# A change to a kernel

A Trainium2 kernel in raw Bass. Each change is traced through the code before it is run; then its result is given, and at the end why.

## The inputs

From the reference program:

~~~python
kernel_name = 'mk_prb_d1_jaxref_r8_c1e1c4'
~~~

The reference program's inputs, by name, type and shape:

~~~text
L0_attn_x: float32 [4, 512, 128]
L0_attn_Wq: float32 [128, 128]
L0_attn_Wk: float32 [128, 128]
L0_attn_Wv: float32 [128, 128]
L0_attn_Wo: float32 [128, 128]
L0_attn_W_down_kv: float32 [128, 32]
L0_attn_W_up_k: float32 [32, 128]
L0_attn_W_up_v: float32 [32, 128]
L0_ffn_Wr: float32 [8, 128]
L0_ffn_br: float32 [8]
L0_ffn_W1: float32 [8, 512, 128]
L0_ffn_b1: float32 [8, 512]
L0_ffn_W2: float32 [8, 128, 512]
L0_ffn_b2: float32 [8, 128]
L0_ffn_ln_w: float32 [128]
L0_ffn_ln_b: float32 [128]
~~~

## The kernel

This version passes the check below. Parts that the changes do not touch are left out, as marked.

~~~python
import concourse.bass as bass
# ... lines 2 to 7 stand in the diff
P = 128
B, S, D = 4, 512, 128
HEADS, HD = 16, 8
LATENT = 32
EXPERTS, F = 8, 512
QT = S // P
TILES = B * QT
PAIRS = B * HEADS
FC = F // P
# ... lines 17 to 33 stand in the diff
        wlatT_sb = sb("wlatT_sb", [LATENT, D])
        wrec_sb = sb("wrec_sb", [D, 2, D])
        wr_sb = sb("wr_sb", [EXPERTS, D])
        wrT_sb = sb("wrT_sb", [D, EXPERTS])
        rows_sb = sb("rows_sb", [1, EXPERTS + 2 * D])
        rows_bc = sb("rows_bc", [P, EXPERTS + 2 * D])
        ones_row = sb("ones_row", [1, P])
# ... lines 41 to 51 stand in the diff
        std = sb("std", [P, TILES])
        rstd = sb("rstd", [P, TILES])
        newton = sb("newton", [P, 3, TILES])
        logits = sb("logits", [P, TILES, EXPERTS])
        rank = sb("rank", [P, TILES, EXPERTS])
        first = sb("first", [P, TILES, EXPERTS])
        second = sb("second", [P, TILES, EXPERTS])
# ... lines 59 to 83 stand in the diff
        x_in = [sem(f"x_in{b}") for b in range(B)]
# ... lines 85 to 91 stand in the diff
        xnT_psum, xnT_ready = sem("xnT_psum"), sem("xnT_ready")
        wT_psum, wT_ready = sem("wT_psum"), sem("wT_ready")
        proj_psum, qk_ready, v_ready, logits_ready = (
            sem(n) for n in ("proj_psum", "qk_ready", "v_ready", "logits_ready"))
        gap_ready, gap_exp = sem("gap_ready"), sem("gap_exp")
        scores_ready, scores_read, max_ready, probs_ready = (
            sem(n) for n in ("scores_ready", "scores_read", "max_ready", "probs_ready"))
        probsT_psum, probsT_ready, attn_psum, attn_read = (
# ... lines 100 to 114 stand in the diff
                sp.dma_start(x_sb[:, b * QT:(b + 1) * QT, :],
                             x[b].rearrange("(t p) d -> p t d", p=P)).then_inc(x_in[b], 16)
            for dst, src in ((ident[:], identity), (wk_sb[:], wk), (wv_sb[:], wv), (wq_sb[:], wq),
                             (wdown_sb[:], w_down), (wup_sb[:, 0, :], w_up_k), (wup_sb[:, 1, :], w_up_v),
                             (wr_sb[:], w_router), (wo_sb[:], wo),
# ... lines 120 to 154 stand in the diff
            nc.tensor.matmul(ps[:, 1, 0:EXPERTS + 2 * D], ones_row[:], rows_sb[:], start=True, stop=True).then_inc(prep_psum, 1)
            pe.wait_ge(kv_sum, 1)
            nc.tensor.transpose(ps[:, 2, 0:D], wk_sb[:], ident[:]).then_inc(prep_psum, 1)
# ... lines 158 to 164 stand in the diff
                pe.wait_ge(xn_ready, (b + 1) * QT)
# ... lines 166 to 171 stand in the diff
                if b:
# ... lines 173 to 179 stand in the diff
                    nc.tensor.matmul(ps[:, 6, t * D:(t + 1) * D], tile, wrec_sb[:, 1, :], start=True, stop=True)
                for t in range(QT):
# ... lines 182 to 190 stand in the diff
                    last = nc.tensor.transpose(ps[:, g % 4, c * P:(c + 1) * P],
                                               src[:, (g % EXPERTS) * FC + c, :], ident[:])
                last.then_inc(wT_psum, 1)
# ... lines 194 to 230 stand in the diff
            last.then_inc(cwT_psum, 1)
            pe.wait_ge(cwT_ready, 1)
            for g in range(4):
                for t in range(4):
                    last = nc.tensor.matmul(ps[:, g, t * D:(t + 1) * D], cwT[:, g * 4 + t, :], b2_sb[:], start=True, stop=True)
            last.then_inc(bias_psum, 1)
            pe.wait_ge(acc_ready, 1)
            with pe.Fori(0, B) as b:
                for e in range(EXPERTS):
                    for c in range(FC):
                        pe.wait_ge(hidden_ready, b * (EXPERTS * FC) + max(e - 1, 0) * FC + (c + 1 if e else 0))
                        nc.tensor.matmul(ps[:, c, :], w1T[:, e * FC + c, :], xnT[:, bass.ds(b * S, S)],
                                         start=True, stop=True).then_inc(hidden_psum, 1)
                    pe.wait_ge(hidden_ready, b * (EXPERTS * FC) + (e + 1) * FC)
                    pe.wait_ge(y_read, b * EXPERTS + max(e - 1, 0))
                    for c in range(FC):
                        for t in range(QT):
                            last = nc.tensor.matmul(ps[:, 4 + e % 2, t * D:(t + 1) * D],
                                                    hidden[:, e % 2, c, t * P:(t + 1) * P], w2T[:, e * FC + c, :],
                                                    start=(c == 0 and t == 0), stop=(c == FC - 1 and t == QT - 1),
                                                    skip_group_check=True)
                    last.then_inc(y_psum, 1)
# ... lines 253 to 259 stand in the diff
                pe.wait_ge(attnT_ready, b + 1)
                for t in range(QT):
                    last = nc.tensor.matmul(ps[:, 4 + b, t * D:(t + 1) * D], attnT[:, b * QT + t, :], wo_sb[:],
                                            start=True, stop=True)
                last.then_inc(wo_psum, 1)
        @block.scalar
        def _(act):
            act.wait_ge(var_ready, 1)
            nc.scalar.activation(std[:], newton[:, 0, :], ACT.Sqrt).then_inc(std_ready, 1)
            for b in range(B):
                act.wait_ge(xnT_psum, b + 1)
                nc.scalar.copy(xnT[:, b * S:(b + 1) * S], ps[:, b, :]).then_inc(xnT_ready, 1)
# ... lines 272 to 279 stand in the diff
                nc.scalar.copy(dst[:, (g % EXPERTS) * FC:(g % EXPERTS + 1) * FC, :],
# ... lines 281 to 295 stand in the diff
                    for c in range(FC):
                        act.wait_ge(hidden_psum, b * (EXPERTS * FC) + (e * FC + c + 1))
                        nc.scalar.activation(hidden[:, e % 2, c, :], ps[:, c, :], ACT.Gelu,
                                             bias=b1T_sb[:, e * FC + c:e * FC + c + 1]).then_inc(hidden_ready, 1)
            for b in range(B):
                act.wait_ge(attnT_psum, b + 1)
                nc.scalar.copy(attnT[:, b * QT:(b + 1) * QT, :], ps[:, b, :].rearrange("p (t f) -> p t f", t=QT)).then_inc(attnT_ready, 1)
            act.wait_ge(z_var, 1)
            nc.scalar.activation(std[:], newton[:, 0, :], ACT.Sqrt).then_inc(z_std, 1)
# ... lines 305 to 314 stand in the diff
                v.wait_ge(done, 1)
                then(nc.vector.reciprocal(rstd[:], std[:]))
                then(nc.vector.tensor_tensor(newton[:, 2, :], rstd[:], rstd[:], ALU.mult))
                then(nc.vector.tensor_tensor(newton[:, 2, :], newton[:, 2, :], newton[:, 0, :], ALU.mult))
# ... lines 319 to 324 stand in the diff
            for b in range(B):
                v.wait_ge(x_in[b], 16)
                for t in range(b * QT, (b + 1) * QT):
                    last = nc.vector.bn_stats(stats[:, t, :], x_sb[:, t, :])
            then(last)
            for t in range(TILES):
                last = nc.vector.bn_aggr(mv[:, t, :], stats[:, t, :])
            then(last)
            refine_rstd(mv[:, :, 1], 1e-5, None, var_ready, std_ready)
# ... lines 334 to 341 stand in the diff
            v.wait_ge(prep_psum, 2)
            nc.vector.tensor_copy(rows_bc[:], ps[:, 1, 0:EXPERTS + 2 * D]).then_inc(prep_copied, 1)
            v.wait_ge(prep_psum, 3)
            nc.vector.tensor_copy(wkvT_sb[:], ps[:, 2, 0:D]).then_inc(prep_copied, 1)
# ... lines 346 to 359 stand in the diff
                then(nc.vector.tensor_reduce(largest, values, AX.X, ALU.max))
                then(nc.vector.tensor_tensor(pick[:], values, largest.unsqueeze(2).to_broadcast([P, TILES, EXPERTS]), ALU.is_equal))
                then(nc.vector.tensor_tensor(pick[:], pick[:], rank[:], ALU.mult))
# ... lines 363 to 367 left out
            nc.vector.tensor_tensor(top[:, 4, :], top[:, 1, :], top[:, 0, :], ALU.subtract).then_inc(gap_ready, 1)
            v.wait_ge(gap_exp, 1)
            then(nc.vector.tensor_scalar(top[:, 6, :], top[:, 5, :], 1.0, None, ALU.add))
            then(nc.vector.reciprocal(top[:, 6, :], top[:, 6, :]))
            then(nc.vector.tensor_tensor(top[:, 7, :], top[:, 5, :], top[:, 6, :], ALU.mult))
# ... lines 373 to 403 stand in the diff
            v.wait_ge(acc_ready, 1)
            with v.Fori(0, B) as b:
                for e in range(EXPERTS):
                    v.wait_ge(y_psum, b * EXPERTS + (e + 1))
                    v.wait_ge(y_read, b * EXPERTS + e)
                    for t in range(QT):
                        tile = acc[:, bass.ds(b * QT + t, 1), :]
                        last = nc.vector.scalar_tensor_tensor(
                            tile, ps[:, 4 + e % 2, t * D:(t + 1) * D], cw[:, bass.ds(b * QT + t, 1), e], tile,
                            ALU.mult, ALU.add)
                    last.then_inc(y_read, 1)
            v.wait_ge(y_read, B * EXPERTS)
            for t in range(TILES):
                last = nc.vector.bn_stats(stats[:, t, :], acc[:, t, :])
            then(last)
            for t in range(TILES):
                last = nc.vector.bn_aggr(mv[:, t, :], stats[:, t, :])
            then(last)
            refine_rstd(mv[:, :, 1], 1e-12, None, z_var, z_std)
            for t in range(TILES):
                last = nc.vector.tensor_scalar(z[:, t, :], acc[:, t, :], mv[:, t, 0:1], rstd[:, t:t + 1],
                                               ALU.subtract, ALU.mult)
            then(last)
# ... lines 427 to 433 stand in the diff
                                        ALU.add).then_inc(out_ready, 1)
NAMES = ["L0_attn_x", "L0_attn_Wq", "L0_attn_Wk", "L0_attn_Wv", "L0_attn_Wo", "L0_attn_W_down_kv",
         "L0_attn_W_up_k", "L0_attn_W_up_v", "L0_ffn_Wr", "L0_ffn_br", "L0_ffn_W1", "L0_ffn_b1",
         "L0_ffn_W2", "L0_ffn_b2", "L0_ffn_ln_w", "L0_ffn_ln_b"]
def kernel(**inputs):
# ... lines 439 to 441 left out
    nc = bacc.Bacc("TRN2", target_bir_lowering=False, num_devices=1)
# ... lines 443 to 449 stand in the diff
    result = run_bass_kernel_spmd(nc, [arrays], core_ids=[0])
    return result.results[0]["out"]
~~~

## The check

Each version is built for the chip and then run in the instruction-level simulator with its race detector on. The run must end, and the outputs must be finite and agree with the reference within bounds. A version can fail by a data race, a semaphore race, a deadlock, NaN or inf, wrong values, a read of memory that it has not written, or a refusal by the build. The simulator fills memory that was never written with NaN and refuses most reads of bytes that still belong to an earlier tile. The race detector takes semaphore waits and drains, with what follows from them, as order. Queue order serves between TensorE's matmuls and transposes, except in the row-tile case below; on another engine it does not order a compute instruction's write after an earlier compute instruction's read, whatever the distance. It also counts as data races, when nothing orders them, two engines on one PSUM bank and 32-partition quadrant, reads included; two matmuls from different row tiles of one tiling mode into one bank and quadrant; and two Pool instructions in which different Q7 cores both read or both write the same 16 partitions, the cores being counted from each operand's start partition. A wait on an engine's compute instruction covers its earlier compute instructions. Most reads of SBUF or PSUM bytes last written under another tensor's name are refused, padding included.

## Change 1, to the kernel above

~~~diff
--- before.py
+++ after.py
@@ -2,6 +2,8 @@
 from concourse import mybir
 from contextlib import ExitStack
 fp32 = mybir.dt.float32
+bf16 = mybir.dt.bfloat16
+i32 = mybir.dt.int32
 ALU = mybir.AluOpType
 ACT = mybir.ActivationFunctionType
 AX = mybir.AxisListType
@@ -17,17 +19,26 @@
 CLAMP = 10000.0
 SCALE = 1.0 / (float(D) ** 0.5 + 1e-8)
 SLOTS = 2
+SAFE = 64.0
+GROUP = 4
+GROUPS = PAIRS // GROUP
+UNITS = 2 * PAIRS
+QUADS = UNITS // GROUP
+PARTS = 3
+PRODUCTS = [(0, 0), (0, 1), (1, 0), (0, 2), (2, 0), (1, 1)]
+VW = HD + 1
 def build(nc, x, wq, wk, wv, wo, w_down, w_up_k, w_up_v, w_router, b_router, w1, b1, w2, b2, ln_w, ln_b,
-          decay, identity, out):
+          decay, identity, fold, mend, head_ones, out):
     with ExitStack() as ctx:
         def sb(name, shape, dt=fp32):
             return ctx.enter_context(nc.sbuf_tensor(name, shape, dt))
         def sem(name):
             return ctx.enter_context(nc.semaphore(name))
         x_sb = sb("x_sb", [P, TILES, D])
-        xn = sb("xn", [P, TILES, D])
+        xn = x_sb
         xnT = sb("xnT", [D, TILES * P])
         wq_sb, wk_sb, wv_sb, wo_sb = (sb(n, [D, D]) for n in ("wq_sb", "wk_sb", "wv_sb", "wo_sb"))
+        wq_cols = sb("wq_cols", [D, D])
         wdown_sb = sb("wdown_sb", [D, LATENT])
         wup_sb = sb("wup_sb", [LATENT, 2, D])
         wkvT_sb = sb("wkvT_sb", [D, D])
@@ -41,11 +52,11 @@
         b1_sb = sb("b1_sb", [EXPERTS * FC, P])
         b1T_sb = sb("b1T_sb", [P, EXPERTS * FC])
         b2_sb = sb("b2_sb", [EXPERTS, D])
-        w1_sb = sb("w1_sb", [P, EXPERTS * FC, D])
-        w2_sb = sb("w2_sb", [D, EXPERTS * FC, P])
+        w_raw = sb("w_raw", [P, 2, EXPERTS * FC, P])
+        w1_sb, w2_sb = w_raw[:, 0], w_raw[:, 1]
+        probs_fast = w_raw[:].rearrange("p a b c -> p (a b c)").rearrange("p (q g n) -> p q g n", q=2, g=GROUP)
         w1T = sb("w1T", [D, EXPERTS * FC, P])
         w2T = sb("w2T", [P, EXPERTS * FC, D])
-        decay_sb = sb("decay_sb", [P, QT, S])
         ident = sb("ident", [P, P])
         stats = sb("stats", [P, TILES, 6])
         mv = sb("mv", [P, TILES, 2])
@@ -59,25 +70,49 @@
         pick = sb("pick", [P, TILES, EXPERTS])
         top = sb("top", [P, 8, TILES])
         cw = sb("cw", [P, TILES, EXPERTS])
-        cwT = sb("cwT", [EXPERTS, TILES, P])
         qT_sb = sb("qT_sb", [D, TILES * P])
         kT_sb = sb("kT_sb", [D, TILES * P])
-        v_sb = sb("v_sb", [P, PAIRS, QT, HD])
-        attn = sb("attn", [P, QT, PAIRS, HD])
-        q_head = sb("q_head", [HD, SLOTS, S])
-        k_head = sb("k_head", [HD, SLOTS, S])
-        clipped = sb("clipped", [P, SLOTS, S])
-        decayed = sb("decayed", [P, SLOTS, S])
+        v_sb = sb("v_sb", [P, TILES, HEADS, VW])
+        attn = qT_sb[:].rearrange("p (t h d) -> p t h d", t=TILES, h=HEADS)
+        fold_sb = sb("fold_sb", [P, 2, S])
+        mend_sb = [sb(f"mend_sb{half}", [P, 2, (2 * half + 2) * P]) for half in range(2)]
+        ones_f = sb("ones_f", [P, HEADS])
+        ones_b = sb("ones_b", [P, HEADS], bf16)
+        squares = sb("squares", [P, 2, S], bf16)
+        square_sums = sb("square_sums", [P, 2 * B])
+        finite = sb("finite", [P, 2 * B])
+        all_finite = sb("all_finite", [P, 1])
+        norm_max = sb("norm_max", [HEADS, B, 2])
+        bound = sb("bound", [HEADS, B])
+        bound_max = sb("bound_max", [HEADS, 1])
+        verdict = sb("verdict", [1, 4])
+        flag = sb("flag", [1, 1], i32)
+        folded = sb("folded", [P, S])
+        parts = sb("parts", [P, 2, PARTS, S], bf16)
+        out_heads = sb("out_heads", [P, S])
+        inv_fast = sb("inv_fast", [P, QT, GROUP, 1])
+        stacked = sb("stacked", [P, 2, 2, HEADS, S], bf16)
+        q_rows, k_rows = stacked[:, 0], stacked[:, 1]
+        words = stacked[:].rearrange("p a b h s -> p (a b h s)").bitcast(fp32)
+        spot = [0]
+        def over(n, size, part=P):
+            a = words[0:part, spot[0]:spot[0] + n * size].rearrange("p (n s) -> p n s", n=n)
+            spot[0] += n * size
+            return a
+        decay_sb = over(QT, S)
+        q_head, k_head = over(SLOTS, S, HD), over(SLOTS, S, HD)
+        clipped, decayed, probs, probsT = (over(SLOTS, S) for _ in range(4))
+        spot[0] = 0
+        hidden = over(2 * FC, S).rearrange("p (a c) s -> p a c s", a=2)
+        cwT = over(TILES, P, EXPERTS)
+        x_again = over(TILES, D)
+        z = over(TILES, D)
         row_max = sb("row_max", [P, SLOTS])
         neg_max = sb("neg_max", [P, SLOTS])
-        probs = sb("probs", [P, SLOTS, S])
         row_sum = sb("row_sum", [P, SLOTS])
         inv_sum = sb("inv_sum", [P, SLOTS])
-        probsT = sb("probsT", [P, SLOTS, S])
-        hidden = sb("hidden", [P, 2, FC, S])
-        acc = sb("acc", [P, TILES, D])
-        attnT = sb("attnT", [D, TILES, P])
-        z = qT_sb[:].rearrange("p (t d) -> p t d", t=TILES)
+        acc = xn
+        attnT = kT_sb[:].rearrange("p (t f) -> p t f", t=TILES)
         ps = ctx.enter_context(nc.psum_tensor("ps", [P, 8, 512], fp32))
         q_scr = nc.dram_tensor("q_scr", (PAIRS, HD, S), fp32, kind="Internal").ap()
         k_scr = nc.dram_tensor("k_scr", (PAIRS, HD, S), fp32, kind="Internal").ap()
@@ -85,7 +120,7 @@
         small_in, w1_in, w2_in, decay_in = sem("small_in"), sem("w1_in"), sem("w2_in"), sem("decay_in")
         scratch_out, stored = sem("scratch_out"), sem("stored")
         head_in = [sem(f"head_in{u}") for u in range(SLOTS)]
-        dve = sem("dve_step")
+        dve, gen_step = sem("dve_step"), sem("gen_step")
         ones_set, kv_sum, var_ready, std_ready, xn_ready = (
             sem(n) for n in ("ones_set", "kv_sum", "var_ready", "std_ready", "xn_ready"))
         prep_psum, prep_copied = sem("prep_psum"), sem("prep_copied")
@@ -100,15 +135,61 @@
             sem(n) for n in ("probsT_psum", "probsT_ready", "attn_psum", "attn_read"))
         cw_ready, cwT_psum, cwT_ready, bias_psum, acc_ready = (
             sem(n) for n in ("cw_ready", "cwT_psum", "cwT_ready", "bias_psum", "acc_ready"))
+        x_back = sem("x_back")
+        const_in, zeroed, v_ones = sem("const_in"), sem("zeroed"), sem("v_ones")
+        squares_ready, norms_psum, norms_read, checks_ready, checks_psum, flag_ready = (
+            sem(n) for n in ("squares_ready", "norms_psum", "norms_read", "checks_ready", "checks_psum", "flag_ready"))
+        parts_ready = sem("parts_ready")
+        rows_in = [sem(f"rows_in{u}") for u in range(2)]
+        pool_step = sem("pool_step")
+        fast_scores, fast_fixed, fast_probs, fast_used, fast_out, fast_heads, fast_outT, fast_done = (
+            sem(n) for n in ("fast_scores", "fast_fixed", "fast_probs", "fast_used", "fast_out", "fast_heads",
+                             "fast_outT", "fast_done"))
+        fast_step, after_step = sem("fast_step"), sem("after_step")
         hidden_psum, hidden_ready, y_psum, y_read = (
             sem(n) for n in ("hidden_psum", "hidden_ready", "y_psum", "y_read"))
         attnT_psum, attnT_ready, wo_psum, z_var, z_std, out_ready = (
             sem(n) for n in ("attnT_psum", "attnT_ready", "wo_psum", "z_var", "z_std", "out_ready"))
-        SMALL = 15
         w_groups = 2 * EXPERTS
         def head_rows(ap, b):
             return ap[:, b * S:(b + 1) * S]
+        def split(eng, waiter, then, b, sides):
+            waiter.wait_ge(const_in, 48)
+            for side in sides:
+                kept = (qT_sb, kT_sb)[side]
+                buf = folded[:]
+                waiter.wait_ge(qk_ready, 2 * b + side + 1)
+                if b:
+                    waiter.wait_ge(rows_in[(b - 1) % 2], len(PRODUCTS) * 2 * 16 * ((b - 1) // 2 + 1))
+                then(eng.tensor_tensor(buf, kept[:, b * S:(b + 1) * S], fold_sb[:, side, :], ALU.mult))
+                then(eng.tensor_copy(parts[:, side, 0, :], buf), parts_ready)
+                then(eng.tensor_tensor(buf, buf, parts[:, side, 0, :], ALU.subtract))
+                then(eng.tensor_copy(parts[:, side, 1, :], buf), parts_ready)
+                then(eng.tensor_tensor(parts[:, side, 2, :], buf, parts[:, side, 1, :],
+                                       ALU.subtract), parts_ready)
         block = ctx.enter_context(nc.Block())
+        @block.gpsimd
+        def _(pool):
+            steps = [0]
+            def then(ins, signal=None):
+                if signal is None:
+                    steps[0] += 1
+                    ins.then_inc(pool_step, 1)
+                    pool.wait_ge(pool_step, steps[0])
+                else:
+                    ins.then_inc(signal, 1)
+                    done[0] += 1
+                    pool.wait_ge(signal, done[0])
+            done = [2 * PARTS]
+            nc.gpsimd.memset(stacked[:], 0.0).then_inc(zeroed, 1)
+            nc.gpsimd.memset(v_sb[:, :, :, HD:VW], 1.0).then_inc(v_ones, 1)
+            pool.wait_ge(parts_ready, 2 * PARTS)
+            split(nc.gpsimd, pool, then, 1, (0, 1))
+            pool.wait_ge(flag_ready, 1)
+            fast = pool.value_load(flag[0:1, 0:1], min_val=0, max_val=1)
+            with pool.If(fast == 1):
+                for b in range(2, B):
+                    split(nc.gpsimd, pool, then, b, (0, 1))
         @block.sync
         def _(sp):
             for b in range(B):
@@ -120,35 +201,61 @@
                              (b1_sb[:], b1.rearrange("e (c p) -> (e c) p", p=P)), (b2_sb[:], b2),
                              (rows_sb[0:1, 0:EXPERTS], b_router.rearrange("(a n) -> a n", a=1)),
                              (rows_sb[0:1, EXPERTS:EXPERTS + D], ln_w.rearrange("(a n) -> a n", a=1)),
-                             (rows_sb[0:1, EXPERTS + D:], ln_b.rearrange("(a n) -> a n", a=1))):
+                             (rows_sb[0:1, EXPERTS + D:], ln_b.rearrange("(a n) -> a n", a=1)), (ones_f[:], head_ones)):
                 sp.dma_start(dst, src).then_inc(small_in, 16)
-            sp.dma_start(decay_sb[:], decay.rearrange("(t p) k -> p t k", p=P)).then_inc(decay_in, 16)
-            sp.dma_start(w1_sb[:], w1.rearrange("e (c p) h -> p (e c) h", p=P)).then_inc(w1_in, 16)
-            sp.dma_start(w2_sb[:].rearrange("p (e c) f -> p e (c f)", c=FC),
+            sp.dma_start(fold_sb[:], fold).then_inc(const_in, 16)
+            for half in range(2):
+                sp.dma_start(mend_sb[half][:], mend[2 * half * P:(2 * half + 2) * P, 0:(2 * half + 2) * P]
+                             .rearrange("(t p) q -> p t q", p=P)).then_inc(const_in, 16)
+            sp.dma_start(w1_sb, w1.rearrange("e (c p) h -> p (e c) h", p=P)).then_inc(w1_in, 16)
+            sp.dma_start(w2_sb.rearrange("p (e c) f -> p e (c f)", c=FC),
                          w2.rearrange("e h f -> h e f")).then_inc(w2_in, 16)
-            sp.wait_ge(qk_ready, 2 * B)
-            for sc, src in ((q_scr, qT_sb), (k_scr, kT_sb)):
-                for b in range(B):
-                    sp.dma_start(sc[b * HEADS:(b + 1) * HEADS].rearrange("h d s -> (h d) s"),
-                                 head_rows(src, b)).then_inc(scratch_out, 16)
-            sp.wait_ge(scratch_out, 2 * B * 16)
-            def load_head(pair, u):
-                sp.dma_start(q_head[:, u:u + 1, :], q_scr[bass.ds(pair, 1)].rearrange("a d s -> d a s")).then_inc(head_in[u], 16)
-                sp.dma_start(k_head[:, u:u + 1, :], k_scr[bass.ds(pair, 1)].rearrange("a d s -> d a s")).then_inc(head_in[u], 16)
-            for u in range(SLOTS):
-                load_head(u, u)
-            with sp.Fori(0, PAIRS // SLOTS - 1) as m:
-                n = m * SLOTS
+            sp.wait_ge(zeroed, 1)
+            def stack_rows(b):
+                for side in range(2):
+                    for part in range(PARTS):
+                        sp.wait_ge(parts_ready, (b * 2 + side) * PARTS + part + 1)
+                        for n, product in enumerate(PRODUCTS):
+                            if product[side] == part:
+                                sp.dma_start(stacked[n * HD:(n + 1) * HD, side, b % 2, :, :],
+                                             parts[:, side, part, :]).then_inc(rows_in[b % 2], 16)
+            stack_rows(0)
+            stack_rows(1)
+            sp.wait_ge(flag_ready, 1)
+            fast = sp.value_load(flag[0:1, 0:1], min_val=0, max_val=1)
+            for b in range(2):
+                sp.wait_ge(rows_in[b], len(PRODUCTS) * 2 * 16)
+            with sp.If(fast == 1):
+                for b in range(2, B):
+                    sp.wait_ge(fast_scores, (b - 1) * UNITS // B)
+                    stack_rows(b)
+            with sp.Else():
+                sp.dma_start(decay_sb, decay.rearrange("(t p) k -> p t k", p=P)).then_inc(decay_in, 16)
+                for sc, src in ((q_scr, qT_sb), (k_scr, kT_sb)):
+                    for b in range(B):
+                        sp.dma_start(sc[b * HEADS:(b + 1) * HEADS].rearrange("h d s -> d h s"),
+                                     head_rows(src, b)).then_inc(scratch_out, 16)
+                sp.wait_ge(scratch_out, 2 * B * 16)
+                def load_head(pair, u):
+                    sp.dma_start(q_head[:, u:u + 1, :], q_scr[bass.ds(pair, 1)].rearrange("a d s -> d a s")).then_inc(head_in[u], 16)
+                    sp.dma_start(k_head[:, u:u + 1, :], k_scr[bass.ds(pair, 1)].rearrange("a d s -> d a s")).then_inc(head_in[u], 16)
                 for u in range(SLOTS):
-                    sp.wait_ge(scores_ready, (n + (u + 1)) * QT)
-                    load_head(n + (SLOTS + u), u)
+                    load_head(u, u)
+                with sp.Fori(0, PAIRS // SLOTS - 1) as m:
+                    n = m * SLOTS
+                    for u in range(SLOTS):
+                        sp.wait_ge(scores_ready, (n + (u + 1)) * QT)
+                        load_head(n + (SLOTS + u), u)
+            sp.wait_ge(cwT_psum, 1)
+            for b in range(B):
+                sp.dma_start(x_again[:, b * QT:(b + 1) * QT, :], x[b].rearrange("(t p) d -> p t d", p=P)).then_inc(x_back, 16)
             for t in range(TILES):
                 sp.wait_ge(out_ready, t + 1)
                 sp.dma_start(out[t // QT, (t % QT) * P:(t % QT + 1) * P, :], z[:, t, :]).then_inc(stored, 16)
             sp.wait_ge(stored, TILES * 16)
         @block.tensor
         def _(pe):
-            pe.wait_ge(small_in, 14 * 16)
+            pe.wait_ge(small_in, 15 * 16)
             pe.wait_ge(ones_set, 1)
             nc.tensor.transpose(ps[:, 0, 0:EXPERTS], wr_sb[:], ident[0:EXPERTS, 0:EXPERTS])
             nc.tensor.transpose(ps[:, 0, 8:40], b1_sb[:], ident[0:32, 0:32]).then_inc(prep_psum, 1)
@@ -158,7 +265,7 @@
             pe.wait_ge(prep_copied, 3)
             nc.tensor.matmul(ps[0:LATENT, 3, 0:D], wdown_sb[:], wkvT_sb[:], start=True, stop=True).then_inc(prep_psum, 1)
             pe.wait_ge(prep_copied, 4)
-            nc.tensor.matmul(ps[:, 4, 0:2 * D], wlatT_sb[:], wup_sb[:].rearrange("l a d -> l (a d)"),
+            nc.tensor.matmul(ps[:, 5, 0:2 * D], wlatT_sb[:], wup_sb[:].rearrange("l a d -> l (a d)"),
                              start=True, stop=True).then_inc(prep_psum, 1)
             pe.wait_ge(prep_copied, 5)
             for b in range(B):
@@ -166,6 +273,13 @@
                 for t in range(QT):
                     last = nc.tensor.transpose(ps[:, b, t * P:(t + 1) * P], xn[:, b * QT + t, :], ident[:])
                 last.then_inc(xnT_psum, 1)
+            def norms(b):
+                pe.wait_ge(squares_ready, 2 * (b + 1))
+                if b:
+                    pe.wait_ge(norms_read, b)
+                for side in range(2):
+                    last = nc.tensor.matmul(ps[0:HEADS, side, :], ones_b[:], squares[:, side, :], start=True, stop=True)
+                last.then_inc(norms_psum, 1)
             for b in range(B):
                 tok = slice(b * S, (b + 1) * S)
                 pe.wait_ge(xnT_ready, b + 1)
@@ -173,7 +287,7 @@
                     pe.wait_ge(qk_ready, 2 * b)
                     pe.wait_ge(v_ready, b)
                     pe.wait_ge(logits_ready, b)
-                nc.tensor.matmul(ps[:, 4, :], wq_sb[:], xnT[:, tok], start=True, stop=True)
+                nc.tensor.matmul(ps[:, 4, :], wq_cols[:], xnT[:, tok], start=True, stop=True)
                 nc.tensor.matmul(ps[:, 5, :], wrec_sb[:, 0, :], xnT[:, tok], start=True, stop=True)
                 for t in range(QT):
                     tile = xnT[:, (b * QT + t) * P:(b * QT + t + 1) * P]
@@ -182,9 +296,18 @@
                     tile = xnT[:, (b * QT + t) * P:(b * QT + t + 1) * P]
                     last = nc.tensor.matmul(ps[:, 7, t * EXPERTS:(t + 1) * EXPERTS], tile, wrT_sb[:], start=True, stop=True)
                 last.then_inc(proj_psum, 1)
+                if b:
+                    norms(b - 1)
+            norms(B - 1)
+            pe.wait_ge(checks_ready, 1)
+            nc.tensor.transpose(ps[0:1, 2, 0:P], all_finite[:], ident[:])
+            nc.tensor.transpose(ps[0:1, 2, P:P + HEADS], bound_max[:], ident[0:HEADS, 0:HEADS]).then_inc(checks_psum, 1)
             for g in range(w_groups):
                 src, loaded = (w1_sb, w1_in) if g < EXPERTS else (w2_sb, w2_in)
                 pe.wait_ge(loaded, 16)
+                if g == 0:
+                    pe.wait_ge(norms_read, B)
+                    pe.wait_ge(flag_ready, 1)
                 if g >= 4:
                     pe.wait_ge(wT_ready, g - 3)
                 for c in range(FC):
@@ -194,37 +317,85 @@
             pe.wait_ge(wT_ready, w_groups)
             pe.wait_ge(qk_ready, 2 * B)
             pe.wait_ge(v_ready, B)
-            def scores(pair, u, t):
-                s = t % SLOTS
-                nc.tensor.matmul(ps[:, s, :], q_head[:, u, t * P:(t + 1) * P], k_head[:, u, :],
-                                 start=True, stop=True).then_inc(scores_ready, 1)
-            def transposes(s):
-                for k in range(QT):
-                    last = nc.tensor.transpose(ps[:, 2 + s, k * P:(k + 1) * P], probs[:, s, k * P:(k + 1) * P], ident[:])
-                last.then_inc(probsT_psum, 1)
-            def outputs(pair, s):
-                for k in range(QT):
-                    last = nc.tensor.matmul(ps[:, 4 + s, 0:HD], probsT[:, s, k * P:(k + 1) * P],
-                                            v_sb[:, bass.ds(pair, 1), k, :], start=(k == 0), stop=(k == QT - 1))
-                last.then_inc(attn_psum, 1)
-            with pe.Fori(0, PAIRS // SLOTS) as m:
-                n = m * SLOTS
-                for u in range(SLOTS):
-                    pe.wait_ge(head_in[u], (n * 16 + 32))
+            fast = pe.value_load(flag[0:1, 0:1], min_val=0, max_val=1)
+            with pe.If(fast == 1):
+                def scores(n):
+                    group, half, g = n // (2 * GROUP), n // GROUP % 2, n % GROUP
+                    b, h = divmod(group * GROUP + g, HEADS)
+                    if n % (UNITS // B) == 0:
+                        pe.wait_ge(rows_in[b % 2], (b // 2 + 1) * len(PRODUCTS) * 2 * 16)
+                    if n >= 2:
+                        pe.wait_ge(fast_probs, n - 1)
+                    for k in range(2):
+                        keys = (2 * half + k) * P
+                        last = nc.tensor.matmul(ps[:, 2 * (n % 2) + k, :], k_rows[:, b % 2, h, keys:keys + P],
+                                                q_rows[:, b % 2, h, :], start=True, stop=True)
+                    last.then_inc(fast_scores, 1)
+                def outputs(quad, k):
+                    group, half = divmod(quad, 2)
+                    tile = 2 * half + k
+                    if k == 0:
+                        pe.wait_ge(fast_probs, (quad + 1) * GROUP)
+                    if tile == 0 and group:
+                        pe.wait_ge(fast_heads, group)
+                    for g in range(GROUP):
+                        b, h = divmod(group * GROUP + g, HEADS)
+                        last = nc.tensor.matmul(ps[32 * g:32 * g + VW, 4, :], v_sb[:, b * QT + tile, h, :],
+                                                probs_fast[:, quad % 2, g, k * S:(k + 1) * S],
+                                                start=(tile == 0), stop=(tile == QT - 1))
+                    if k == 1:
+                        last.then_inc(fast_used, 1)
+                def turn(group):
+                    pe.wait_ge(fast_heads, group + 1)
+                    if group:
+                        pe.wait_ge(fast_done, group)
                     for t in range(QT):
-                        s = t % SLOTS
-                        step = (n + u) * QT + t
-                        if u or t >= SLOTS:
-                            pe.wait_ge(scores_read, step - 1)
-                        else:
-                            pe.wait_ge(scores_read, (n + u) * QT + (t - t % SLOTS))
-                        scores(n + u, u, t)
-                        pe.wait_ge(probs_ready, step + 1)
-                        transposes(s)
-                        pe.wait_ge(probsT_ready, step + 1)
-                        outputs(n + u, s)
+                        last = nc.tensor.transpose(ps[:, 5, t * P:(t + 1) * P], out_heads[:, t * P:(t + 1) * P], ident[:])
+                    last.then_inc(fast_outT, 1)
+                scores(0)
+                scores(1)
+                for n in range(2, UNITS + 4):
+                    if n < UNITS:
+                        scores(n)
+                    quad, at = divmod(n - 1 - GROUP, GROUP)
+                    if 0 <= quad < QUADS and at < 2:
+                        outputs(quad, at)
+                    if quad >= 1 and quad % 2 == 0 and at == 2:
+                        turn(quad // 2 - 1)
+                turn(GROUPS - 1)
+                pe.wait_ge(fast_done, GROUPS)
+            with pe.Else():
+                def scores(pair, u, t):
+                    s = t % SLOTS
+                    nc.tensor.matmul(ps[:, s, :], q_head[:, u, t * P:(t + 1) * P], k_head[:, u, :],
+                                     start=True, stop=True).then_inc(scores_ready, 1)
+                def transposes(s):
+                    for k in range(QT):
+                        last = nc.tensor.transpose(ps[:, 2 + s, k * P:(k + 1) * P], probs[:, s, k * P:(k + 1) * P], ident[:])
+                    last.then_inc(probsT_psum, 1)
+                def outputs(b, h, s):
+                    for k in range(QT):
+                        last = nc.tensor.matmul(ps[:, 4 + s, 0:HD], probsT[:, s, k * P:(k + 1) * P],
+                                                v_sb[:, bass.ds(b * QT + k, 1), bass.ds(h, 1), 0:HD], start=(k == 0), stop=(k == QT - 1))
+                    last.then_inc(attn_psum, 1)
+                with pe.Fori(0, B) as b, pe.Fori(0, HEADS // SLOTS) as m:
+                    n = b * HEADS + m * SLOTS
+                    for u in range(SLOTS):
+                        pe.wait_ge(head_in[u], (n * 16 + 32))
+                        for t in range(QT):
+                            s = t % SLOTS
+                            step = (n + u) * QT + t
+                            if u or t >= SLOTS:
+                                pe.wait_ge(scores_read, step - 1)
+                            else:
+                                pe.wait_ge(scores_read, (n + u) * QT + (t - t % SLOTS))
+                            scores(n + u, u, t)
+                            pe.wait_ge(probs_ready, step + 1)
+                            transposes(s)
+                            pe.wait_ge(probsT_ready, step + 1)
+                            outputs(b, m * SLOTS + u, s)
+                pe.wait_ge(attn_read, PAIRS * QT)
             pe.wait_ge(cw_ready, 1)
-            pe.wait_ge(attn_read, PAIRS * QT)
             for g in range(4):
                 for t in range(4):
                     last = nc.tensor.transpose(ps[0:EXPERTS, g, t * P:(t + 1) * P], cw[:, g * 4 + t, :], ident[:])
@@ -253,7 +424,7 @@
             for b in range(B):
                 for t in range(QT):
                     last = nc.tensor.transpose(ps[:, b, t * P:(t + 1) * P],
-                                               attn[:, t, b * HEADS:(b + 1) * HEADS, :].rearrange("p h d -> p (h d)"), ident[:])
+                                               attn[:, b * QT + t, :, :].rearrange("p h d -> p (h d)"), ident[:])
                 last.then_inc(attnT_psum, 1)
             pe.wait_ge(y_read, B * EXPERTS)
             for b in range(B):
@@ -272,8 +443,12 @@
             for b in range(B):
                 tok = slice(b * S, (b + 1) * S)
                 act.wait_ge(proj_psum, b + 1)
-                nc.scalar.mul(qT_sb[:, tok], ps[:, 4, :], SCALE).then_inc(qk_ready, 1)
-                nc.scalar.copy(kT_sb[:, tok], ps[:, 5, :]).then_inc(qk_ready, 1)
+                if b:
+                    act.wait_ge(norms_psum, b)
+                for side, (kept, scale) in enumerate(((qT_sb, SCALE), (kT_sb, 1.0))):
+                    nc.scalar.activation(squares[:, side, :], ps[:, 4 + side, :], ACT.Square, scale=scale,
+                                         accum_out=square_sums[:, 2 * b + side:2 * b + side + 1]).then_inc(squares_ready, 1)
+                    nc.scalar.mul(kept[:, tok], ps[:, 4 + side, :], scale).then_inc(qk_ready, 1)
             for g in range(0, w_groups):
                 dst = w1T if g < EXPERTS else w2T
                 act.wait_ge(wT_psum, g + 1)
@@ -281,15 +456,26 @@
                                ps[:, g % 4, :].rearrange("p (c f) -> p c f", c=FC)).then_inc(wT_ready, 1)
             act.wait_ge(gap_ready, 1)
             nc.scalar.activation(top[:, 5, :], top[:, 4, :], ACT.Exp).then_inc(gap_exp, 1)
-            with act.Fori(0, PAIRS) as n:
-                for t in range(QT):
-                    s = t % SLOTS
-                    step = n * QT + t
-                    act.wait_ge(max_ready, step + 1)
-                    nc.scalar.activation(probs[:, s, :], decayed[:, s, :], ACT.Exp, bias=neg_max[:, s:s + 1],
-                                         accum_out=row_sum[:, s:s + 1]).then_inc(probs_ready, 1)
-                    act.wait_ge(probsT_psum, step + 1)
-                    nc.scalar.copy(probsT[:, s, :], ps[:, 2 + s, :]).then_inc(probsT_ready, 1)
+            act.wait_ge(flag_ready, 1)
+            fast = act.value_load(flag[0:1, 0:1], min_val=0, max_val=1)
+            with act.If(fast == 1):
+                for n in range(UNITS):
+                    quad, g = divmod(n, GROUP)
+                    act.wait_ge(fast_fixed, n + 1)
+                    if quad >= 2 and g == 0:
+                        act.wait_ge(fast_used, quad - 1)
+                    nc.scalar.activation(probs_fast[:, quad % 2, g, :].rearrange("p (k q) -> p k q", k=2),
+                                         ps[:, 2 * (n % 2):2 * (n % 2) + 2, :], ACT.Exp).then_inc(fast_probs, 1)
+            with act.Else():
+                with act.Fori(0, PAIRS) as n:
+                    for t in range(QT):
+                        s = t % SLOTS
+                        step = n * QT + t
+                        act.wait_ge(max_ready, step + 1)
+                        nc.scalar.activation(probs[:, s, :], decayed[:, s, :], ACT.Exp, bias=neg_max[:, s:s + 1],
+                                             accum_out=row_sum[:, s:s + 1]).then_inc(probs_ready, 1)
+                        act.wait_ge(probsT_psum, step + 1)
+                        nc.scalar.copy(probsT[:, s, :], ps[:, 2 + s, :]).then_inc(probsT_ready, 1)
             with act.Fori(0, B) as b:
                 for e in range(EXPERTS):
                     act.wait_ge(y_psum, b * EXPERTS + max(e - 1, 0))
@@ -305,10 +491,16 @@
         @block.vector
         def _(v):
             steps = [0]
-            def then(ins, n=1):
-                steps[0] += 1
-                ins.then_inc(dve, 1)
-                v.wait_ge(dve, steps[0])
+            split_done = [0]
+            def then(ins, signal=None):
+                if signal is None:
+                    steps[0] += 1
+                    ins.then_inc(dve, 1)
+                    v.wait_ge(dve, steps[0])
+                else:
+                    ins.then_inc(signal, 1)
+                    split_done[0] += 1
+                    v.wait_ge(signal, split_done[0])
             def refine_rstd(var, eps, waits, signal, done):
                 then(nc.vector.tensor_scalar(newton[:, 0, :], var, eps, None, ALU.add))
                 nc.vector.tensor_copy(newton[:, 1, :], newton[:, 0, :]).then_inc(signal, 1)
@@ -319,6 +511,7 @@
                 then(nc.vector.tensor_scalar(newton[:, 2, :], newton[:, 2, :], -0.5, 1.5, ALU.mult, ALU.add))
                 then(nc.vector.tensor_tensor(rstd[:], rstd[:], newton[:, 2, :], ALU.mult))
             nc.vector.memset(ones_row[:], 1.0).then_inc(ones_set, 1)
+            then(nc.vector.memset(ps[:, 4, :], 0.0))
             for e in range(EXPERTS):
                 last = nc.vector.memset(rank[:, :, e:e + 1], float(EXPERTS - e))
             then(last)
@@ -334,8 +527,11 @@
             for t in range(TILES):
                 nc.vector.tensor_scalar(xn[:, t, :], x_sb[:, t, :], mv[:, t, 0:1], rstd[:, t:t + 1],
                                         ALU.subtract, ALU.mult).then_inc(xn_ready, 1)
-            v.wait_ge(small_in, 14 * 16)
+            v.wait_ge(small_in, 15 * 16)
             nc.vector.tensor_tensor(wk_sb[:], wk_sb[:], wv_sb[:], ALU.add).then_inc(kv_sum, 1)
+            then(nc.vector.tensor_copy(wq_cols[:].rearrange("p (d h) -> p d h", h=HEADS),
+                                       wq_sb[:].rearrange("p (h d) -> p d h", d=HD)))
+            then(nc.vector.tensor_copy(ones_b[:], ones_f[:]))
             v.wait_ge(prep_psum, 1)
             nc.vector.tensor_copy(wrT_sb[:], ps[:, 0, 0:EXPERTS])
             nc.vector.tensor_copy(b1T_sb[:], ps[:, 0, 8:40]).then_inc(prep_copied, 1)
@@ -346,14 +542,37 @@
             v.wait_ge(prep_psum, 4)
             nc.vector.tensor_copy(wlatT_sb[:], ps[0:LATENT, 3, 0:D]).then_inc(prep_copied, 1)
             v.wait_ge(prep_psum, 5)
-            nc.vector.tensor_copy(wrec_sb[:], ps[:, 4, 0:2 * D].rearrange("p (a d) -> p a d", a=2)).then_inc(prep_copied, 1)
+            then(nc.vector.tensor_copy(wrec_sb[:, 0, :].rearrange("p (d h) -> p d h", h=HEADS),
+                                       ps[:, 5, 0:D].rearrange("p (h d) -> p d h", d=HD)))
+            nc.vector.tensor_copy(wrec_sb[:, 1, :], ps[:, 5, D:2 * D]).then_inc(prep_copied, 1)
+            def norm_maxima(b):
+                v.wait_ge(norms_psum, b + 1)
+                nc.vector.tensor_reduce(norm_max[:, b, :], ps[0:HEADS, 0:2, :], AX.X, ALU.max).then_inc(norms_read, 1)
+            def check_range():
+                v.wait_ge(squares_ready, 2 * B)
+                then(nc.vector.tensor_scalar(finite[:], square_sums[:], 1e30, None, ALU.is_le))
+                v.wait_ge(norms_read, B)
+                then(nc.vector.tensor_reduce(all_finite[:], finite[:], AX.X, ALU.min))
+                then(nc.vector.tensor_tensor(bound[:], norm_max[:, :, 0], norm_max[:, :, 1], ALU.mult))
+                nc.vector.tensor_reduce(bound_max[:], bound[:], AX.X, ALU.max).then_inc(checks_ready, 1)
+                v.wait_ge(checks_psum, 1)
+                then(nc.vector.tensor_reduce(verdict[:, 0:1], ps[0:1, 2, 0:P], AX.X, ALU.min))
+                then(nc.vector.tensor_reduce(verdict[:, 1:2], ps[0:1, 2, P:P + HEADS], AX.X, ALU.max))
+                then(nc.vector.tensor_scalar(verdict[:, 2:3], verdict[:, 1:2], SAFE * SAFE, None, ALU.is_le))
+                nc.vector.tensor_tensor(flag[:], verdict[:, 2:3], verdict[:, 0:1], ALU.mult).then_inc(flag_ready, 1)
             for b in range(B):
                 v.wait_ge(proj_psum, b + 1)
-                nc.vector.tensor_copy(v_sb[:, b * HEADS:(b + 1) * HEADS, :, :],
-                                      ps[:, 6, :].rearrange("p (k h d) -> p h k d", k=QT, h=HEADS)).then_inc(v_ready, 1)
+                nc.vector.tensor_copy(v_sb[:, b * QT:(b + 1) * QT, :, 0:HD],
+                                      ps[:, 6, :].rearrange("p (k h d) -> p k h d", k=QT, h=HEADS)).then_inc(v_ready, 1)
                 nc.vector.tensor_tensor(logits[:, b * QT:(b + 1) * QT, :],
                                         ps[:, 7, 0:QT * EXPERTS].rearrange("p (t e) -> p t e", t=QT),
                                         rows_bc[:, None, 0:EXPERTS].to_broadcast([P, QT, EXPERTS]), ALU.add).then_inc(logits_ready, 1)
+                if b:
+                    norm_maxima(b - 1)
+                if b == 0:
+                    split(nc.vector, v, then, 0, (0, 1))
+            norm_maxima(B - 1)
+            check_range()
             v.wait_ge(logits_ready, B)
             def top_one(values, largest, onehot):
                 ranks = top[:, 2, :]
@@ -373,31 +592,64 @@
             then(nc.vector.tensor_tensor(first[:], first[:], top[:, 6, :].unsqueeze(2).to_broadcast([P, TILES, EXPERTS]), ALU.mult))
             then(nc.vector.tensor_tensor(second[:], second[:], top[:, 7, :].unsqueeze(2).to_broadcast([P, TILES, EXPERTS]), ALU.mult))
             nc.vector.tensor_tensor(cw[:], first[:], second[:], ALU.add).then_inc(cw_ready, 1)
-            v.wait_ge(decay_in, 16)
-            base = steps[0]
-            LOOP = 3
-            with v.Fori(0, PAIRS) as n:
-                for t in range(QT):
-                    s = t % SLOTS
-                    step = n * QT + t
-                    v.wait_ge(scores_ready, step + 1)
-                    nc.vector.tensor_scalar(clipped[:, s, :], ps[:, s, :], CLAMP, -CLAMP, ALU.min, ALU.max).then_inc(scores_read, 1)
-                    v.wait_ge(scores_read, step + 1)
-                    v.wait_ge(probs_ready, n * QT + max(t - 1, 0))
-                    nc.vector.tensor_tensor(decayed[:, s, :], clipped[:, s, :], decay_sb[:, t, :], ALU.mult).then_inc(dve, 1)
-                    v.wait_ge(dve, step * LOOP + (base + 1))
-                    nc.vector.tensor_reduce(row_max[:, s:s + 1], decayed[:, s, :], AX.X, ALU.max).then_inc(dve, 1)
-                    v.wait_ge(dve, step * LOOP + (base + 2))
-                    nc.vector.tensor_scalar(neg_max[:, s:s + 1], row_max[:, s:s + 1], -1.0, None, ALU.mult).then_inc(max_ready, 1)
-                    v.wait_ge(probs_ready, step + 1)
-                    nc.vector.reciprocal(inv_sum[:, s:s + 1], row_sum[:, s:s + 1]).then_inc(dve, 1)
-                    v.wait_ge(dve, step * LOOP + (base + 3))
-                    v.wait_ge(attn_psum, step + 1)
-                    nc.vector.tensor_scalar(attn[:, t, bass.ds(n, 1), :], ps[:, 4 + s, 0:HD].unsqueeze(1), inv_sum[:, s:s + 1], None,
-                                            ALU.mult).then_inc(attn_read, 1)
-            steps[0] = base + LOOP * PAIRS * QT
+            v.wait_ge(flag_ready, 1)
+            fast = v.value_load(flag[0:1, 0:1], min_val=0, max_val=1)
+            with v.If(fast == 1):
+                v.wait_ge(const_in, 48)
+                def heads(group):
+                    v.wait_ge(fast_used, 2 * (group + 1))
+                    if group:
+                        v.wait_ge(fast_outT, group)
+                    nc.vector.tensor_copy(out_heads[:], ps[:, 4, :]).then_inc(fast_heads, 1)
+                def normalise(group):
+                    b, h = divmod(group * GROUP, HEADS)
+                    v.wait_ge(fast_outT, group + 1)
+                    turned = ps[:, 5, :].rearrange("p (t g w) -> p t g w", t=QT, g=GROUP)
+                    nc.vector.reciprocal(inv_fast[:], turned[:, :, :, HD:VW]).then_inc(fast_step, 1)
+                    v.wait_ge(fast_step, group + 1)
+                    nc.vector.tensor_tensor(attn[:, b * QT:(b + 1) * QT, h:h + GROUP, :], turned[:, :, :, 0:HD],
+                                            inv_fast[:].to_broadcast([P, QT, GROUP, HD]), ALU.mult).then_inc(fast_done, 1)
+                for n in range(UNITS + 2 * GROUP):
+                    if n < UNITS:
+                        half = n // GROUP % 2
+                        wide = (2 * half + 2) * P
+                        scores = ps[:, 2 * (n % 2):2 * (n % 2) + 2, 0:wide]
+                        v.wait_ge(fast_scores, n + 1)
+                        nc.vector.tensor_tensor(scores, scores, mend_sb[half][:],
+                                                ALU.mult).then_inc(fast_fixed, 1)
+                    group, at = divmod(n - 2 * GROUP, 2 * GROUP)
+                    if group >= 0 and at == 3:
+                        heads(group)
+                    if group >= 0 and at == 6:
+                        normalise(group)
+                heads(GROUPS - 1)
+                normalise(GROUPS - 1)
+            with v.Else():
+                v.wait_ge(decay_in, 16)
+                base = 0
+                LOOP = 3
+                with v.Fori(0, B) as b, v.Fori(0, HEADS) as h:
+                    n = b * HEADS + h
+                    for t in range(QT):
+                        s = t % SLOTS
+                        step = n * QT + t
+                        v.wait_ge(scores_ready, step + 1)
+                        nc.vector.tensor_scalar(clipped[:, s, :], ps[:, s, :], CLAMP, -CLAMP, ALU.min, ALU.max).then_inc(scores_read, 1)
+                        v.wait_ge(scores_read, step + 1)
+                        v.wait_ge(probs_ready, n * QT + max(t - 1, 0))
+                        nc.vector.tensor_tensor(decayed[:, s, :], clipped[:, s, :], decay_sb[:, t, :], ALU.mult).then_inc(gen_step, 1)
+                        v.wait_ge(gen_step, step * LOOP + (base + 1))
+                        nc.vector.tensor_reduce(row_max[:, s:s + 1], decayed[:, s, :], AX.X, ALU.max).then_inc(gen_step, 1)
+                        v.wait_ge(gen_step, step * LOOP + (base + 2))
+                        nc.vector.tensor_scalar(neg_max[:, s:s + 1], row_max[:, s:s + 1], -1.0, None, ALU.mult).then_inc(max_ready, 1)
+                        v.wait_ge(probs_ready, step + 1)
+                        nc.vector.reciprocal(inv_sum[:, s:s + 1], row_sum[:, s:s + 1]).then_inc(gen_step, 1)
+                        v.wait_ge(gen_step, step * LOOP + (base + 3))
+                        v.wait_ge(attn_psum, step + 1)
+                        nc.vector.tensor_scalar(attn[:, bass.ds(b * QT + t, 1), bass.ds(h, 1), :], ps[:, 4 + s, 0:HD].unsqueeze(1).unsqueeze(1), inv_sum[:, s:s + 1], None,
+                                                ALU.mult).then_inc(attn_read, 1)
             v.wait_ge(cwT_psum, 1)
-            then(nc.vector.tensor_copy(cwT[:].rearrange("e t p -> e (t p)"), ps[0:EXPERTS, 0:4, :].rearrange("e g p -> e (g p)")))
+            then(nc.vector.tensor_copy(cwT.rearrange("e t p -> e (t p)"), ps[0:EXPERTS, 0:4, :].rearrange("e g p -> e (g p)")))
             nc.vector.tensor_copy(top[:, 3, :], top[:, 2, :]).then_inc(cwT_ready, 1)
             v.wait_ge(bias_psum, 1)
             nc.vector.tensor_tensor(acc[:], ps[:, 0:4, :].rearrange("p g (t d) -> p (g t) d", t=4), xn[:], ALU.add).then_inc(acc_ready, 1)
@@ -427,7 +679,8 @@
             wide = lambda a: rows_bc[:, None, EXPERTS + a * D:EXPERTS + (a + 1) * D].to_broadcast([P, TILES, D])
             then(nc.vector.tensor_tensor(z, z, wide(0), ALU.mult))
             then(nc.vector.tensor_tensor(z, z, wide(1), ALU.add))
-            then(nc.vector.tensor_tensor(z, z, x_sb[:], ALU.add))
+            v.wait_ge(x_back, B * 16)
+            then(nc.vector.tensor_tensor(z, z, x_again, ALU.add))
             v.wait_ge(wo_psum, B)
             for t in range(TILES):
                 nc.vector.tensor_tensor(z[:, t, :], ps[:, 4 + t // QT, (t % QT) * D:(t % QT + 1) * D], z[:, t, :],
@@ -443,7 +696,14 @@
     arrays = {name: np.ascontiguousarray(inputs[name]) for name in NAMES}
     at = np.arange(S, dtype=np.float32)
     arrays["decay"] = np.exp(np.float32(-0.01 * 0.01) * np.abs(at[:, None] - at[None, :])).astype(np.float32)
+    rate = 0.01 * 0.01
+    place = np.arange(S, dtype=np.float64)
+    arrays["fold"] = np.ascontiguousarray(np.broadcast_to(
+        np.stack([np.exp(-rate * place), np.exp(rate * place)]).astype(np.float32), (P, 2, S)))
+    arrays["mend"] = np.exp(-2 * rate * np.maximum(place[:, None] - place[None, :], 0)).astype(np.float32)
+    arrays["head_ones"] = np.tile(np.eye(HEADS, dtype=np.float32), (HD, 1))
     arrays["identity"] = np.eye(P, dtype=np.float32)
+    arrays = {n: arrays[n] for n in NAMES + ["decay", "identity", "fold", "mend", "head_ones"]}
     aps = [nc.dram_tensor(n, a.shape, mybir.dt.from_np(a.dtype), kind="ExternalInput").ap() for n, a in arrays.items()]
     out = nc.dram_tensor("out", (B, S, D), fp32, kind="ExternalOutput").ap()
     build(nc, *aps, out)
~~~

### Trace

1. The diff, in order.
- Names: `GROUP=4`, `GROUPS=16`, `UNITS=128`, `QUADS=32`, `PARTS=3`, six `PRODUCTS`, `VW=9`.
- Buffers: `xn`/`acc` become `x_sb`; w1 and w2 share `w_raw`, also viewed as `probs_fast`; `attn` lies over `qT_sb`, `attnT` over `kT_sb`; decay, heads, probs, `hidden`, `cwT`, `x_again`, `z` lie over `stacked`; `v_sb` is [P,16,16,9].
- Semaphores: `zeroed`, `v_ones`, `parts_ready`, `rows_in`, `norms_*`, `checks_*`, `flag_ready`, `fast_*`, `x_back`.
- New Pool block: two memsets, splits of batches 1 to 3.
- SP: constants, row stacking, an If/Else, x reloaded.
- PE: prep matmul to bank 5, norms in banks 0/1, checks in bank 2, fast branch in banks 0 to 5, old path under Else.
- ACT: squares, fast exp. Vector: bank 4 memset, reordered columns, range check, fast branch with `heads` and `normalise`.
- Host: fold, mend, head_ones.

2. Does SBUF fit? Bytes per partition: x_sb through b2_sb 26,464; w_raw, w1T, w2T 65,536 (92,000); ident, statistics, routing, top 4,928 (96,928); qT, kT, v_sb 25,600 (122,528); fold and mend 10,240 (132,768); ones_f, ones_b, squares 2,144 (134,912); small check tensors 140 (135,052); folded, parts, out_heads, inv_fast 10,304 (145,356); stacked 65,536 (210,892); four row scalars 32 (210,924). The Trainium skill's SBUF page gives about 208 KiB usable. That leaves about 1,900 bytes, more than the padding of some twenty small tensors to 32 bytes would take. The `words` view has 16,384 words; the first carving uses 8,192 and the second 4096+2048+2048+2048=10,240. Both fit.

3. In-place `xn`: bn_stats and bn_aggr are waited before the normalising write, and PE waits on `xn_ready`. `x_again` is reloaded after `cwT_psum`, which follows PE's last attention read of `stacked`, and Vector waits `x_back` at 64. Closed.

4. PSUM in preparation and checks. The bank 4 memset is followed by a `dve` wait, and PE's `prep_copied` waits cover it before the projections. Norms for b write banks 0/1 after `squares_ready` 2(b+1), which covers ACT's xnT copies; the next norms wait `norms_read` b+1. Bank 2 checks are read before `flag_ready`, and PE waits that at g=0. Closed by `pe.wait_ge(flag_ready, 1)`.

5. Parts and rows. Vector's split for b=0 raises `parts_ready` to 6 and Pool waits for 6 before writing 7 to 12 for b=1. Pool waits `rows_in[0]` at 192 = 6·2·16 before it overwrites `parts`. For b=2 it waits `rows_in[1]` 192, for b=3 `rows_in[0]` 384. SP waits `fast_scores` 32 before refilling slot 0. The stacking DMA pairs [8,16,512] with [128,512], equal counts in d-then-h order; whether the builder takes unequal shapes is not shown, though element counts agree. Only dim 0 steps partitions on each side.

6. The ones column. Pool runs
`nc.gpsimd.memset(stacked[:], 0.0).then_inc(zeroed, 1)`
`nc.gpsimd.memset(v_sb[:, :, :, HD:VW], 1.0).then_inc(v_ones, 1)`
and PE in `outputs` reads `v_sb[:, b * QT + tile, h, :]`, nine columns. Does PE learn that the second memset has ended? `v_ones` is waited nowhere in the changed code. `v_ready` comes from Vector, which writes only 0:HD.

7. An indirect order is tried. `outputs(0,0)` runs at n=5. By then PE has waited `rows_in[0]` 192, `flag_ready` and `fast_probs` 4. The `rows_in[0]` DMAs of batch 0 follow `sp.wait_ge(zeroed, 1)` and `parts_ready` 1 to 6. `zeroed` belongs to the first memset, so it says nothing of the next one. `parts_ready` 1 to 6 are Vector's. `flag_ready` and `fast_fixed` come from Vector, whose inputs are ACT, PE and constants. Pool's later increments, 7 to 12, reach PE through `rows_in[1]`, first waited at n=32. So quads 0 to 6 at least read column 8 with no order after Pool's write. This is a data race in the fast branch, provided the flag is 1.

8. The flag: finite sums and norm products at most 4096. The else branch reads only `0:HD`, so this race belongs to the fast branch. The fast branch looks intended for ordinary drawn inputs.

9. Fast scores: `scores(n)` waits `fast_probs` n-1, so the bank pair 2(n%2) of unit n-2 has been read. Vector mends after `fast_scores` n+1, ACT reads after `fast_fixed` n+1. `probs_fast` slot reuse waits `fast_used` quad-1. Four outputs in bank 4 use separate quadrants, each with its own start, so their zero regions are disjoint. Closed.

10. Does the skew deadlock? At n=14 Vector mends unit 14 and then `normalise(0)` waits `fast_outT` 1. PE gives that at n=15 after `scores(15)`, which needs `fast_probs` 14, units 0 to 13, already mended. `heads(0)` at n=11 needs `fast_used` 2, given on PE at n=10. Neither waits on the other in a circle.

11. Last trips. Vector's loop is `range(UNITS + 2 * GROUP)`, n to 135. At n=131, divmod(123,8)=(15,3), so `heads(15)` runs; at n=134, (15,6), `normalise(15)` runs. After the loop `heads(GROUPS - 1)` and `normalise(GROUPS - 1)` run again. Is the repeat ordered?

12. On the repeat, `fast_outT` is already 16. The second reciprocal writes `inv_fast` while nothing has waited `fast_done` 16 on Vector, so the first multiply's read is not ordered before that write. Its increment takes `fast_step` to 17, but the wait is `group + 1` = 16, already met by the first call. The following multiply reads `inv_fast` unordered. The Trainium skill's VectorE page states that DRAIN does not make a same-engine read after write safe. This is a second data race. For groups 0 to 15 on the first call, `fast_outT` g+1 follows PE's `fast_done` g wait, so those close.

13. `attn` over `qT_sb`: batch b is written only after its rows were stacked and scored, hence after its split read. `attnT` over `kT_sb` is written at the end. Both close.

14. Ranking: the build appears to fit and no wait cycle appears. The first fault met is PE's unordered read of Pool's ones column at n=5; the repeated final normalisation is another, also on every schedule of the fast branch. In simulated time the memset may well land early, so values could be right, but order is missing. The forecast is a data race.

Verdict before the run: it fails with a data race (chance of passing: 4 in 100).

### Result

The version failed with a data race.

~~~text
RaceCondition: Single-core race (core 0)
READ(v_sb) without proper synchronization with prior op WRITE(v_sb) which is Pool instruction #6, but this READ is only synchronized with Pool instructions through #5.
Prior Instruction I-53 :  PL Memset out=[dt.float32@v_sb_set+8:[[2304, 128], [9, 256]]] mode=Const constant=1065353216  update:S[v_ones]++1
Current Instruction I-576 :  PE Matmult wait:S[fast_probs]>=4 out=[dt.float32@ps_set+2048:[[4096, 9], [1, 512]]] in=[dt.float32@w_raw_set:[[8192, 128], [1, 512]], dt.float32@v_sb_set:[[2304, 128], [1, 9]]] start_tensor_calc=True stop_tensor_calc=False tile_size=(128, 32) tile_position=(0, 0) 
~~~

## Trying a fix

Steps 6 and 7 found this: I-53, Pool #6, is the `v_ones` memset of column 8; I-576, waiting `fast_probs` 4, is the first matmul of `outputs(0, 0)`, ordered only through Pool #5. PE needs `v_ones`. Step 12's repeated last group goes too.

~~~diff
--- before.py
+++ after.py
@@ -318,4 +318,5 @@
             pe.wait_ge(qk_ready, 2 * B)
             pe.wait_ge(v_ready, B)
+            pe.wait_ge(v_ones, 1)
             fast = pe.value_load(flag[0:1, 0:1], min_val=0, max_val=1)
             with pe.If(fast == 1):
@@ -623,6 +624,4 @@
                     if group >= 0 and at == 6:
                         normalise(group)
-                heads(GROUPS - 1)
-                normalise(GROUPS - 1)
             with v.Else():
                 v.wait_ge(decay_in, 16)
~~~

The wait orders every later PE read of `v_sb` after Pool's memset, which waits for nothing, so it adds no cycle. The Vector loop reaches n=135 and already runs `heads(15)` at 131 and `normalise(15)` at 134, so removing the tail leaves `fast_heads`, `fast_step` and `fast_done` at 16. The remaining risk is a fault later in the fast branch or in the reused buffers; the recounted waits there look closed. Chance of passing: 85 in 100.

The patched version passed the check.

The run confirms that the two hunks together pass; it was not on a chip. The wait cures the reported race. It stands ahead of the branch, so the Else path, which reads only `0:HD`, also waits, slightly more order than that path needs. The removed tail only repeated group 15, so no part of the change is given up. No run tested either hunk alone. Another place for the wait is just before `scores(0)`.

## Why change 1 failed

The deciding rule is in the check: between engines, order comes from waits and drains and what follows from them, and a wait on a compute instruction covers earlier compute instructions on its engine, not later ones. Before the change Vector alone wrote `v_sb`, and `pe.wait_ge(v_ready, B)` covered it all.

The Trainium skill's architecture overview likewise calls unsynchronised access by independent engines a real hazard. The small memset directly follows one proven complete and the read comes much later, so actual damage is unclear and not run.

The trace in hindsight. The forecast of a data race was right. Steps 6 and 7 decided it, and they hold. Step 2's recount gives 210,924 bytes, about 1,900 spare; in step 7, quads 0 to 6 are uncovered.

Step 8 is loose on the bound: `bound` multiplies maxima of squared norms, so 4096 limits products of squared norms, which limits products of norms to 64. Step 8 took the fast branch as intended for ordinary inputs; the named PE read lies in that branch, which settles that the flag was 1. The build and the walk up to that read are settled by the first run.

The second race of steps 11 and 12, the repeated `normalise(15)`, was never reported by a run. The patched version lacks it, since the calls after the loop are gone, and its pass shows no further fault in the fast branch with these inputs. It says nothing of the Else branch.

To carry over. When a tensor gains a column filled once by another engine, find a wait that reaches the reader from that very write or a later compute instruction on its engine; a semaphore of the preceding instruction does not cover it. A software-pipelined loop whose range already drains the last group should not be followed by the same helper call, whose fixed semaphore targets are already met.
